# A change to a kernel

A Trainium2 kernel in raw Bass for eight cores. Each change is traced through the code before it is run; then its result is given, and at the end why.

## The inputs

From the reference program:

~~~python
kernel_name = 'mk_seq_preln_d1_jaxref_2048_a7bc33'
def setup_inputs(seed: int = 0):
    np.random.seed(seed)
    _w = jnp.asarray
    def _L0_attn_setup():
        import jax, jax.numpy as jnp
        import numpy as np
        import math
        B, T, D = (2, 2048, 2048)
        H, G, DQ, DV = (16, 4, 128, 128)
        REP = H // G
        ROPE_THETA = 10000.0
        def _rope(x):
            t = x.shape[2]
            inv_freq = 1.0 / ROPE_THETA ** (jnp.arange(0, DQ, 2, dtype=jnp.float32) / DQ)
            freqs = jnp.arange(t, dtype=jnp.float32)[:, None] * inv_freq[None, :]
            freqs = jnp.repeat(freqs, 2, axis=-1)
            cos, sin = (jnp.cos(freqs), jnp.sin(freqs))
            x2 = x.reshape(*x.shape[:-1], DQ // 2, 2)
            rot = jnp.stack([-x2[..., 1], x2[..., 0]], axis=-1).reshape(x.shape)
            return x * cos + rot * sin
        def _alibi(t):
            slopes = 2.0 ** (-jnp.arange(1, H + 1, dtype=jnp.float32) * 8.0 / H)
            pos = jnp.arange(t, dtype=jnp.float32)
            diff = jnp.abs(pos[:, None] - pos[None, :])
            return -diff[None, :, :] * slopes[:, None, None]
        key = jax.random.key(seed)
        ks = jax.random.split(key, 5)
        s = 0.02
        return {'hidden_states': jax.random.normal(ks[0], (B, T, D), jnp.float32), 'Wq': jax.random.normal(ks[1], (D, H * DQ), jnp.float32) * s, 'Wk': jax.random.normal(ks[2], (D, G * DQ), jnp.float32) * s, 'Wv': jax.random.normal(ks[3], (D, G * DV), jnp.float32) * s, 'Wo': jax.random.normal(ks[4], (H * DV, D), jnp.float32) * s, 'bo': jnp.zeros((D,), jnp.float32)}
    _L0_attn_in = _L0_attn_setup()
    def _L0_ffn_setup():
        import jax, jax.numpy as jnp
        import numpy as np
        GROUP_SIZE = 64
        def ternary_quant(w_fp32, g=GROUP_SIZE):
            w = w_fp32.astype(jnp.bfloat16)
            w_g = w.reshape(-1, g)
            scale = jnp.clip(jnp.mean(jnp.abs(w_g), axis=-1, keepdims=True), 1e-08, None)
            q = jnp.clip(jnp.round(w_g / scale), -1, 1)
            w_hat = (q * scale).reshape(w.shape)
            return w + jax.lax.stop_gradient(w_hat - w)
        def rms_norm(x):
            eps = jnp.finfo(x.dtype).eps.astype(jnp.float32)
            xf = x.astype(jnp.float32)
            inv = jax.lax.rsqrt(jnp.mean(xf * xf, axis=-1, keepdims=True) + eps)
            return (xf * inv).astype(x.dtype)
        key = jax.random.key(seed)
        k1, k2, k3 = jax.random.split(key, 3)
        B, S, D = (2, 2048, 2048)
        H = 4 * D
        x = jax.random.normal(k1, (B, S, D), dtype=jnp.float32).astype(jnp.bfloat16)
        w_gate_up = jax.random.normal(k2, (2 * H, D), dtype=jnp.float32) * 0.02
        w_proj = jax.random.normal(k3, (D, H), dtype=jnp.float32) * 0.02
        return {'x': x, 'w_gate_up': w_gate_up, 'w_proj': w_proj}
    _L0_ffn_in = _L0_ffn_setup()
    _d = {
        "L0_attn_hidden_states": _L0_attn_in["hidden_states"],
        "L0_attn_Wq": _L0_attn_in["Wq"],
        "L0_attn_Wk": _L0_attn_in["Wk"],
        "L0_attn_Wv": _L0_attn_in["Wv"],
        "L0_attn_Wo": _L0_attn_in["Wo"],
        "L0_attn_bo": _L0_attn_in["bo"],
        "L0_ffn_w_gate_up": _L0_ffn_in["w_gate_up"],
        "L0_ffn_w_proj": _L0_ffn_in["w_proj"],
    }
    _x0 = _d["L0_attn_hidden_states"]
    _d["L0_attn_hidden_states"] = jax.random.normal(jax.random.fold_in(jax.random.key(seed), 1), (2, 4096, 2048), dtype=_x0.dtype)
    del _x0
    return _d
~~~

## The kernel

This version passes the check below. Parts that the changes do not touch are left out, as marked.

~~~python
import numpy as np
import ml_dtypes
from contextlib import ExitStack
import concourse.bass as bass
import concourse.mybir as mybir
F32 = mybir.dt.float32
BF16 = mybir.dt.bfloat16
AF = mybir.ActivationFunctionType
ALU = mybir.AluOpType
AX = mybir.AxisListType
BF = ml_dtypes.bfloat16
SOFTCAP = 30.0
ROPE_THETA = 10000.0
LN_EPS = 1e-5
RMS_EPS = float(np.finfo(np.float32).eps)
SCALE_MIN = float(np.float32(BF(1e-8)))
T, D, H, G, HFF = 4096, 2048, 16, 4, 8192
DC = D // 128
NT, NCH = T // 128, T // 512
ORDER = (0, 2, 3, 4, 1, 5, 6, 7)
NSTEP = 144
NSLOT = 8
OWN = 128 * NSLOT
GW = G * 128
REP = H // G
# ... lines 26 to 28 left out
NBLK = NB1 + DC * 4
BASE = 16512
KB = 1024
CS = 1.0 / (SOFTCAP * float(np.sqrt(128.0)))
SLOPES = [float(np.float32(2.0) ** np.float32(-(h + 1) * 8.0 / H)) for h in range(H)]
def tiles_of(lane):
    return [lane + 4 * k for k in range(8)] + [t for t in range(NT) if t % 4 != lane]
def quad(b):
    return (b, 8 + 3 * b, 9 + 3 * b, 10 + 3 * b)
def wo_dc(n):
    return n if n < DC else 2 * DC - 1 - n
def wo_slot(n):
    return n % 6 if n < DC else (wo_slot(2 * DC - 1 - n) if n < DC + 6 else wo_slot(n - 6))
def wo_loaded(n):
    return n < DC or n >= DC + 6
def wo_count(n):
    return sum(1 for k in range(n + 1) if wo_loaded(k) and wo_slot(k) == wo_slot(n))
GROUPS = ([(blk, tc) for tc in range(2) for blk in range(4)]
          + [(blk, tc) for blk in range(4, NB1) for tc in range(2)])
def done(blk):
    if blk < 4:
        return 5 + blk
    return 2 * blk + 2 if blk < NB1 else 2 * NB1 + blk - NB1 + 1
def gate_count(blk, tc):
    return blk + 1 + tc if blk >= 4 else 2 * tc + blk // 2 + 1
def up_count(blk, tc):
    return blk + tc if blk >= 5 else 2 * tc + blk // 2 + 1
def chunk_items(ci, kinds):
    return [(kind, ci, i) for kind in kinds for i in range(4)]
ITEMS = (chunk_items(0, "TKV") + [("Q", 0, h) for h in range(8)] + chunk_items(1, "TKV")
         + [("Q", 0, h) for h in range(8, 16)] + chunk_items(2, "TKV") + chunk_items(3, "TKV")
         + chunk_items(4, "TKV") + [("Q", 4, h) for h in range(16)]
         + chunk_items(5, "TKV") + chunk_items(6, "TKV") + chunk_items(7, "TKV"))
NPRE = 32
SHARE = [4, 8, 8]
for n_items, n_steps in ((12, 8), (40, 28), (12, 20), (12, 24)):
    SHARE += [n_items * (i + 1) // n_steps - n_items * i // n_steps for i in range(n_steps)]
SHARE += [0] * (NSTEP - len(SHARE))
STEPS = [(k, g, b) for k in range(NSLOT) for g in range(G) for b in range(k + 1)]
def place(item):
    return ITEMS.index(item)
def ended(item):
    return sum(1 for it in ITEMS[:place(item) + 1] if it[0] != "T")
def roped(item):
    return sum(1 for it in ITEMS[:place(item)] if it[0] in "KQ")
def valued(item):
    return sum(1 for it in ITEMS[:place(item)] if it[0] == "V")
def queried(item):
    return sum(1 for it in ITEMS[:place(item)] if it[0] == "Q")
def first_bank(item):
    return sum(2 if it[0] == "T" else 1 for it in ITEMS[:place(item)])
BANK_USE = [(it, j) for it in ITEMS for j in range(2 if it[0] == "T" else 1)]
def head_place(i, m):
    return 4 * (i + 1) // (m + 1)
def diagonals(n):
    return sum(1 for k, g, b in STEPS[:n + 1] if k == b)
def x_slot(n):
    return n % 4 if n < 8 else n % 2
def x_count(n):
    return sum(1 for m in range(n + 1) if x_slot(m) == x_slot(n))
def x_before(n):
    return max([m for m in range(n) if x_slot(m) == x_slot(n)], default=-1)
def host_inputs(ins):
    x = np.ascontiguousarray(np.asarray(ins["x"], dtype=np.float32))
    inv = (1.0 / ROPE_THETA ** (np.arange(0, 128, 2, dtype=np.float64) / 128))
    split = np.concatenate([np.arange(0, 128, 2), np.arange(1, 128, 2)])
    wk = np.asarray(ins["Wk"], dtype=np.float32).reshape(DC, 128, G, 128)[:, :, :, split]
    wkt = np.ascontiguousarray(wk.transpose(1, 0, 2, 3)).reshape(128, DC * GW)
    wv = np.asarray(ins["Wv"], dtype=np.float32).reshape(DC, 128, GW)
    wvt = np.ascontiguousarray(wv.transpose(1, 0, 2)).reshape(128, DC * GW)
    wq = np.asarray(ins["Wq"], dtype=np.float32).reshape(DC, 128, H, 128)[:, :, :, split]
    wqt = np.ascontiguousarray(wq.transpose(2, 1, 0, 3)).reshape(H * 128, DC * 128)
    abias = np.zeros((128, H * 8), dtype=np.float32)
    for h in range(H):
        for b in range(8):
            abias[:, h * 8 + b] = np.float32(
                np.float64(CS) * np.float64(SLOPES[h]) * (b * -512.0))
    bo_fm = np.ascontiguousarray(np.asarray(ins["bo"], dtype=np.float32).reshape(128, DC))
    wo = np.asarray(ins["Wo"], dtype=np.float32).reshape(H, 128, 128, DC)
    wot = np.ascontiguousarray(wo.transpose(3, 1, 0, 2)).reshape(DC * 128, H * 128)
    w1 = np.asarray(ins["w_gate_up"], dtype=np.float32).reshape(2, 4, 128, 16, 128, 16)
    w1t = w1.transpose(1, 3, 0, 4, 5, 2).reshape(NB1 * 128, D)
    w2 = np.asarray(ins["w_proj"], dtype=np.float32).reshape(128, DC, 4, 128, 16)
    w2t = w2.transpose(1, 2, 3, 4, 0).reshape(DC * 4 * 128, 2048)
    wt = np.concatenate([w1t, w2t], axis=0)
    p = np.arange(128, dtype=np.int64)
    in_maps = []
    for c in range(8):
        b, lane = c // 4, c % 4
        tiles = np.array(tiles_of(lane))
        order = (tiles[:, None] * 128 + p[None, :]).reshape(-1)
        qall = order[:OWN]
        xs = x[b][order, :]
# ... lines 122 to 124 left out
        near = np.array([tiles[t] - tiles[0] for t in quad(0)])
        dist = (128 * near[None, :, None] + p[:, None, None] - p[None, None, :]).reshape(128, 512)
        in_maps.append(dict(
            x_all=xs, wq=wqt, wk=wkt, wv=wvt,
            wo=wot, bo_fm=bo_fm, wt=wt,
            cos_fm=cos_fm, sin_fm=sin_fm,
            ident=np.eye(128, dtype=BF), ones_sq=np.ones((128, 128), dtype=BF),
            blk4=np.kron(np.eye(32, dtype=np.float32), np.ones((4, 4), dtype=np.float32)).astype(BF),
            x_ofm=np.ascontiguousarray(
                xs[:OWN, :].T.reshape(128, DC, OWN).transpose(1, 0, 2)).reshape(D, OWN),
            abias=abias, dist=dist.astype(np.float32), causal=(dist <= 0).astype(BF),
        ))
    return in_maps
def assemble(results):
    out = np.empty((2, T, D), dtype=np.float32)
    for c in range(8):
        b, lane = c // 4, c % 4
        qall = (np.array(tiles_of(lane)[:NSLOT])[:, None] * 128 + np.arange(128)[None, :]).reshape(-1)
        out[b, qall, :] = results[c]["out_fm"].reshape(DC, 128, OWN).transpose(2, 1, 0).reshape(OWN, D)
    return out
SEMS = ("const wkv atab taba tabb xt0 xt1 xt2 xt3 wq0 wq1 wq2 bns bna half vareps rstd lnout ltp levac proj rope vevac "
        "qk stt tanh expo mask pv cevac dcopy recip ctx "
        "wo0 wo1 wo2 wo3 wo4 wo5 xin0 xin1 xin2 xin3 womm wores x1copy x1sq x1stat s2small s2rs ln2 x1store "
        "raw0 raw1 raw2 raw3 wpart wtot wsc wabs wsgn wmask wmul wq grp gate up sq sqmm "
        "r2small r2ln r2rs x1ld0 x1ld1 oscale oadd out0 out1").split()
class Prog:
    pass
def build():
    nc = bass.Bass("TRN2", target_bir_lowering=False)
    P = Prog()
    P.nc = nc
    top = ExitStack()
    EI, EO = "ExternalInput", "ExternalOutput"
    ap = {}
    for n_, sh, dt_, kd in [
        ("x_all", [T, D], F32, EI),
        ("wq", [H * 128, DC * 128], F32, EI), ("wk", [128, DC * GW], F32, EI),
        ("wv", [128, DC * GW], F32, EI), ("wo", [H * 128, D], F32, EI),
        ("bo_fm", [128, DC], F32, EI),
        ("wt", [NBLK * 128, 2048], F32, EI), ("x_ofm", [D, OWN], F32, EI),
        ("cos_fm", [128, T], F32, EI), ("sin_fm", [128, T], F32, EI),
        ("ident", [128, 128], BF16, EI), ("ones_sq", [128, 128], BF16, EI), ("blk4", [128, 128], BF16, EI),
        ("abias", [128, H * 8], F32, EI), ("dist", [128, 512], F32, EI), ("causal", [128, 512], BF16, EI),
        ("out_fm", [D, OWN], F32, EO),
        ("x1s", [D, OWN], F32, "Internal"),
    ]:
        ap[n_] = nc.dram_tensor(n_, sh, dt_, kind=kd).ap()
    P.ap = ap
    P.s = {s: top.enter_context(nc.semaphore(s)) for s in SEMS}
    P.pq = top.enter_context(nc.psum_tensor("pq4", [128, 2048], F32))
    P.p4 = top.enter_context(nc.psum_tensor("pf4t", [128, 512], F32))
    P.p5 = top.enter_context(nc.psum_tensor("pf5t", [128, 512], F32))
    P.p6 = top.enter_context(nc.psum_tensor("pf6t", [128, 512], F32))
    P.p7 = top.enter_context(nc.psum_tensor("pf7t", [128, 512], F32))
    b = {}
    P.b = b
    def at(off, name, shape, dtype):
        b[name] = nc.alloc_sbuf_tensor_at(name, shape, dtype, offset=BASE + off)
        size = shape[1] * (4 if dtype == F32 else 2)
        end = off + (size + 31) // 32 * 32
        assert BASE + end <= 229344, name
        return end
# ... lines 187 to 263 left out
def pf(P, i, tw=512):
    if i < 4:
        return P.pq[:, i * 512: i * 512 + tw]
    return (P.p4, P.p5, P.p6, P.p7)[i - 4][:, 0:tw]
def own(P, name, dc, tc):
    return P.b[name][:, dc * OWN + tc * 512: dc * OWN + tc * 512 + 512]
def key_tile(P, g, st):
    o = (st // 4) * 2048 + g * 512 + (st % 4) * 128
    return P.b["kfm"][:, o:o + 128]
def value_tile(P, st):
    o = (7 - st // 4) * 2048 + (st % 4) * 512
    return P.b["vtm"][:, o:o + 512]
def q_cols(P, k, g):
    o = k * 2048 + g * 512
    return P.b["qctx"][:, o:o + 512]
def ctx_half(P, hc, tc):
    return P.b["qctx"][:, tc * 8192:(tc + 1) * 8192].rearrange("p (k f) -> p k f", f=2048)[:, :, hc * 128:hc * 128 + 128]
def lnfm(P, ci):
    return P.b["lnfm1" if ci == 1 else "lnfm0"]
def probs(P, n, i):
    return P.b[f"pr{n % 2}"][:].rearrange("p (h k q) -> p h k q", h=4, k=4)[:, :, i, :]
def chunk(P, k, c):
    return P.b[f"aw{k % 4}"][:, c * 128:(c + 1) * 128]
def sum_bank(P, k):
    return pf(P, (6 if k < 4 else 4) + k % 2)
def pe_program(e, P):
    s, b, pq = P.s, P.b, P.pq
    ident, ones = b["ident_sb"], b["ones_sq_sb"]
    e.wait_ge(s["const"], 64)
    def wait_bank(u):
        if u >= 2:
            (kind, ci, i), j = BANK_USE[u - 2]
            if kind == "T":
                e.wait_ge(s["levac"], 2 * (4 * ci + i) + j + 1)
            elif kind == "V":
                e.wait_ge(s["vevac"], valued((kind, ci, i)) + 1)
            else:
                e.wait_ge(s["rope"], 4 * roped((kind, ci, i)) + 3)
    def project(item):
        kind, ci, i = item
        u = first_bank(item)
        ln = lnfm(P, ci)
        if kind == "T":
            n = 4 * ci + i
            e.wait_ge(s["lnout"], n + 1)
            for j in range(2):
                wait_bank(u + j)
                tp = pf(P, 6 + (u + j) % 2).bitcast(BF16)
                for c in range(8):
                    m = e.transpose(tp[:, c * 128:(c + 1) * 128],
                                    b[f"ln1tm{n % 2}"][:, (8 * j + c) * 128:(8 * j + c + 1) * 128], ident[:])
                m.then_inc(s["ltp"], 1)
            return
        bank = pf(P, 6 + u % 2)
        wait_bank(u)
        if kind == "Q":
            n = queried(item)
            e.wait_ge(s[f"wq{n % 3}"], 16 * (n // 3 + 1))
            for dc in range(DC):
                m = e.matmul(bank, b[f"wqh{n % 3}"][:, dc * 128:(dc + 1) * 128], ln[:, dc * 512:(dc + 1) * 512],
                             start=(dc == 0), stop=(dc == DC - 1))
        elif kind == "K":
            if i == 0:
                e.wait_ge(s["levac"], 8 * ci + 8)
                e.wait_ge(s["wkv"], 32)
            for dc in range(DC):
                m = e.matmul(bank, b["wkb"][:, dc * GW + i * 128: dc * GW + i * 128 + 128],
                             ln[:, dc * 512:(dc + 1) * 512], start=(dc == 0), stop=(dc == DC - 1))
        else:
            for dc in range(DC):
                m = e.matmul(bank, ln[:, dc * 512 + i * 128: dc * 512 + i * 128 + 128],
                             b["wvb"][:, dc * GW:(dc + 1) * GW], start=(dc == 0), stop=(dc == DC - 1))
        m.then_inc(s["proj"], 1)
    def scores(n):
        k, g, bq = STEPS[n]
        if n:
            e.wait_ge(s["stt"], 4 * n)
        a = 4 if k >= 4 else 0
        e.wait_ge(s["rope"], 4 * roped(("Q", a, 4 * g + 3)) + 4)
        last = max(ORDER.index(st // 4) for st in quad(bq))
        e.wait_ge(s["rope"], 4 * roped(("K", last, g)) + 4)
        for i, st in enumerate(quad(bq)):
            m = e.matmul(pq[:, i * 512:(i + 1) * 512], key_tile(P, g, st), q_cols(P, k, g), start=True, stop=True)
        m.then_inc(s["qk"], 1)
    def weighted(n):
        k, g, bq = STEPS[n]
        if bq == k:
            e.wait_ge(s["mask"], 4 * diagonals(n))
        else:
            e.wait_ge(s["expo"], 4 * n + 4)
        if bq == 0 and n:
            e.wait_ge(s["cevac"], 4 * k + g)
            e.wait_ge(s["dcopy"], 4 * k + g)
        last = max(ORDER.index(st // 4) for st in quad(bq))
        e.wait_ge(s["vevac"], valued(("V", last, 3)) + 1)
        for i, st in enumerate(quad(bq)):
            first, end = bq == 0 and i == 0, bq == k and i == 3
            e.matmul(P.p4[:], value_tile(P, st)[:, g * 128:(g + 1) * 128], probs(P, n, i), start=first, stop=end)
        for i in range(4):
            first, end = bq == 0 and i == 0, bq == k and i == 3
            m = e.matmul(P.p5[:], ones[:], probs(P, n, i), start=first, stop=end)
        m.then_inc(s["pv"], 1)
    for item in ITEMS[:NPRE]:
        project(item)
    scores(0)
    at = NPRE
    for n in range(NSTEP):
        if n + 1 < NSTEP:
            scores(n + 1)
        for item in ITEMS[at:at + SHARE[n]]:
            project(item)
        at += SHARE[n]
        weighted(n)
    e.wait_ge(s["ctx"], 32)
    def block_sum(k):
        e.wait_ge(s["wabs"], k + 1)
        if k == 4:
            e.wait_ge(s["s2small"], 2)
        if k >= 2:
            e.wait_ge(s["wsc"], 2 * (k - 2) + 1)
        for c in range(4):
            m = e.matmul(sum_bank(P, k), b["blk4_sb"][:], b[f"aw{k % 4}"][:, c * 512:(c + 1) * 512],
                         start=(c == 0), stop=(c == 3))
        m.then_inc(s["wtot"], 1)
    def ln2_stat(n):
        tc, dc = divmod(n, DC)
        e.wait_ge(s["x1copy"], n + 1)
        if n == DC:
            e.wait_ge(s["wsc"], 8)
        e.matmul(pf(P, 4 + 2 * tc), b["ones_sq_sb"][:], b[f"x1b{n % 2}"][:], start=(dc == 0), stop=(dc == DC - 1))
        e.wait_ge(s["x1sq"], n + 1)
        e.matmul(pf(P, 5 + 2 * tc), b["ones_sq_sb"][:], b[f"x1q{n % 2}"][:], start=(dc == 0), stop=(dc == DC - 1)
                 ).then_inc(s["x1stat"], 1)
# ... lines 397 to 410 left out
    def square_sum(hc):
        e.wait_ge(s["sq"], hc + 1)
        if hc == 0:
            e.wait_ge(s["s2small"], 6)
        for tc in range(2):
            m = e.matmul(pf(P, 6 + tc), b["ones_sq_sb"][:], b[f"sq{hc % 2}"][:, tc * 512: tc * 512 + 512],
                         start=(hc == 0), stop=(hc == NH2 - 1))
        m.then_inc(s["sqmm"], 1)
    for g, (blk, tc) in enumerate(GROUPS):
        if tc == 0 or blk < 4:
            e.wait_ge(s["wq"], blk + 1)
        if g < 4:
            e.wait_ge(s["wores"], 29 + g)
# ... lines 424 to 442 left out
    for k in range(NB1, NBLK):
        db, sb = divmod(k - NB1, 4)
        e.wait_ge(s["wq"], k + 1)
        if sb == 0:
            if db == 0:
# ... lines 448 to 464 left out
def act_program(e, P):
    s, b = P.s, P.b
    def project(item):
        kind, ci, i = item
        u = first_bank(item)
        if kind == "T":
            n = 4 * ci + i
            if i == 0 and ci >= 2:
                e.wait_ge(s["proj"], ended(ITEMS[place(item) - 1]))
            for j in range(2):
                e.wait_ge(s["ltp"], 2 * n + j + 1)
                e.copy(out=lnfm(P, ci)[:].rearrange("p (dc n) -> p dc n", n=512)
                       [:, 8 * j:8 * j + 8, i * 128:(i + 1) * 128],
                       in_=pf(P, 6 + (u + j) % 2).bitcast(BF16).rearrange("p (k n) -> p k n", n=128)
                       ).then_inc(s["levac"], 1)
        elif kind == "V":
            e.wait_ge(s["proj"], ended(item))
            e.activation(out=value_tile(P, 4 * ORDER[ci] + i), in_=pf(P, 6 + u % 2), func=AF.Copy
                         ).then_inc(s["vevac"], 1)
    def leave(n):
        k, g, bq = STEPS[n]
        e.wait_ge(s["pv"], n + 1)
        e.activation(out=q_cols(P, k, g), in_=P.p4[:], func=AF.Copy).then_inc(s["cevac"], 1)
        if n >= 1:
            e.wait_ge(s["ctx"], 4 * k + g)
        e.activation(out=b["dsb"][:], in_=P.p5[:], func=AF.Copy).then_inc(s["dcopy"], 1)
    for item in ITEMS[:NPRE]:
        project(item)
    e.wait_ge(s["atab"], 48)
    at = NPRE
    for n in range(NSTEP):
        k, g, bq = STEPS[n]
        items = ITEMS[at:at + SHARE[n]]
        at += SHARE[n]
        for h in range(4):
            for i, item in enumerate(items):
                if head_place(i, len(items)) == h:
                    project(item)
            c = (4 * g + h) * 8 + k - bq
            e.wait_ge(s["stt"], 4 * n + h + 1)
            e.activation(out=b[f"u{h}"][:], in_=b[f"u{h}"][:], func=AF.Tanh, scale=CS, bias=b["abias_sb"][:, c:c + 1]
                         ).then_inc(s["tanh"], 1)
            e.wait_ge(s["tanh"], 4 * n + h + 1)
            if n >= 2 and h == 0:
                e.wait_ge(s["pv"], n - 1)
            e.activation(out=b[f"pr{n % 2}"][:, h * 512:(h + 1) * 512], in_=b[f"u{h}"][:], func=AF.Exp, scale=SOFTCAP
                         ).then_inc(s["expo"], 1)
            if h == 1 and n and bq == 0:
                leave(n - 1)
    leave(NSTEP - 1)
    e.wait_ge(s["ctx"], 32)
    def weight_parts(k):
        e.wait_ge(s[f"raw{k % 4}"], 16 * (k // 4 + 1))
        if k >= 4:
            e.wait_ge(s["grp"], done(k - 4))
        e.activation(out=b[f"aw{k % 4}"][:], in_=b[f"raw{k % 4}"][:], func=AF.Abs).then_inc(s["wabs"], 1)
        e.wait_ge(s["wabs"], k + 1)
        e.activation(out=b[f"raw{k % 4}"][:], in_=b[f"raw{k % 4}"][:], func=AF.Sign).then_inc(s["wsgn"], 1)
    def half_rstd(tc):
        e.wait_ge(s["s2small"], 4 * tc + 4)
        e.activation(out=b["smr"][:], in_=b["smv"][:], func=AF.Ln).then_inc(s["s2rs"], 1)
        e.wait_ge(s["s2rs"], 2 * tc + 1)
        e.activation(out=b["smr"][:], in_=b["smr"][:], func=AF.Exp, scale=-0.5).then_inc(s["s2rs"], 1)
    def square(hc):
        e.wait_ge(s["up"], up_count(2 * hc + 1, 1))
        if hc >= 2:
            e.wait_ge(s["sqmm"], hc - 1)
        e.activation(out=b[f"sq{hc % 2}"][:], in_=b["hn"][:, hc * OWN:(hc + 1) * OWN], func=AF.Square
                     ).then_inc(s["sq"], 1)
    for n in range(2 * DC):
# ... lines 535 to 537 left out
        if n >= 2:
            e.wait_ge(s["x1stat"], n - 1)
        e.activation(out=b[f"x1b{n % 2}"][:], in_=x1, func=AF.Copy).then_inc(s["x1copy"], 1)
        e.activation(out=b[f"x1q{n % 2}"][:], in_=x1, func=AF.Square).then_inc(s["x1sq"], 1)
        if n in (3, 6, 9, 12):
            weight_parts(n // 3 - 1)
# ... lines 544 to 546 left out
    for g, (blk, tc) in enumerate(GROUPS):
        if blk % 2 == 0:
            hc = blk // 2
            e.wait_ge(s["grp"], g + 1)
            if hc == 12 and tc == 0:
                e.wait_ge(s["ln2"], 4 * DC)
                e.wait_ge(s["x1store"], 32 * DC)
            e.activation(out=own(P, "hn", hc, tc), in_=pf(P, g % 4), func=AF.Silu).then_inc(s["gate"], 1)
        if tc == 1:
            weight_parts(blk + 4)
            if blk % 2 == 0 and blk >= 2:
                square(blk // 2 - 1)
    for k in range(NB1, NBLK):
        if k == NB1 + 3:
            for tc in range(2):
                rb = b["rbc"][:, tc * 512: tc * 512 + 512]
                e.wait_ge(s["r2small"], tc + 1)
                e.activation(out=rb, in_=rb, func=AF.Ln).then_inc(s["r2ln"], 1)
                e.wait_ge(s["r2ln"], tc + 1)
                e.activation(out=rb, in_=rb, func=AF.Exp, scale=-0.5).then_inc(s["r2rs"], 1)
        if k + 4 < NBLK:
            weight_parts(k + 4)
        if k == NB1:
            square(k // 2 - 1)
def dve_program(e, P):
    s, b = P.s, P.b
    def group_scales(k):
        e.wait_ge(s["wtot"], k + 1)
        e.reduce_sum(b[f"wpart{k % 2}"][:].unsqueeze(2), sum_bank(P, k).rearrange("p (c j) -> p j c", c=4), axis=AX.X
                     ).then_inc(s["wpart"], 1)
        e.wait_ge(s["wpart"], k + 1)
        e.tensor_scalar(b[f"wsc{k % 4}"][:], b[f"wpart{k % 2}"][:], 1.0 / 64, SCALE_MIN, ALU.mult, ALU.max
                        ).then_inc(s["wsc"], 1)
        e.wait_ge(s["wsc"], 2 * k + 1)
        e.tensor_scalar(b[f"wth{k % 4}"][:], b[f"wsc{k % 4}"][:], 0.5, None, ALU.mult).then_inc(s["wsc"], 1)
    def ternary(k):
        a3 = b[f"aw{k % 4}"][:].rearrange("p (c j) -> p c j", c=16)
        e.wait_ge(s["wsc"], 2 * k + 2)
        e.wait_ge(s["wabs"], k + 1)
        e.tensor_tensor(a3, a3, b[f"wth{k % 4}"][:].unsqueeze(1).broadcast_to([128, 16, 128]), ALU.is_gt
                        ).then_inc(s["wmask"], 1)
        e.wait_ge(s["wmask"], k + 1)
        e.tensor_tensor(a3, a3, b[f"wsc{k % 4}"][:].unsqueeze(1).broadcast_to([128, 16, 128]), ALU.mult
                        ).then_inc(s["wmul"], 1)
        e.wait_ge(s["wmul"], k + 1)
        e.wait_ge(s["wsgn"], k + 1)
        e.tensor_mul(b[f"aw{k % 4}"][:], b[f"aw{k % 4}"][:], b[f"raw{k % 4}"][:]).then_inc(s["wq"], 1)
    def x_stats(n):
        x, st, mv = b[f"xt{x_slot(n)}"], b[f"bst{n % 2}"], b[f"mv{n % 4}"]
        e.wait_ge(s[f"xt{x_slot(n)}"], 16 * x_count(n))
        if n >= 2:
            e.wait_ge(s["bna"], n - 1)
        if n >= 4:
            e.wait_ge(s["lnout"], n - 3)
        for c in range(4):
            e.bn_stats(st[:, 6 * c:6 * c + 6], x[:, 512 * c:512 * c + 512]).then_inc(s["bns"], 1)
        e.wait_ge(s["bns"], 4 * n + 4)
        e.bn_aggr(mv[:], st[:]).then_inc(s["bna"], 1)
    def x_normal(n):
        e.wait_ge(s["rstd"], n + 1)
        if n >= 2:
            e.wait_ge(s["ltp"], 2 * (n - 2) + 2)
        e.tensor_scalar(b[f"ln1tm{n % 2}"][:], b[f"xt{x_slot(n)}"][:], b[f"mv{n % 4}"][:, 0:1], b[f"rs{n % 4}"][:],
                        ALU.subtract, ALU.mult).then_inc(s["lnout"], 1)
    def project(item):
        kind, ci, i = item
        if kind == "T":
            n = 4 * ci + i
            if n + 2 < NT:
                x_normal(n + 2)
            if n + 3 < NT:
                x_stats(n + 3)
            return
        if kind == "V":
            return
        r = roped(item)
        c = ORDER[ci]
        cos, sin = (b["cosa"], b["sina"]) if c < 2 else (b["cosb"], b["sinb"])
        ps = pf(P, 6 + first_bank(item) % 2)
        if kind == "K" and i == 0:
            e.wait_ge(s["taba" if c < 2 else "tabb"], 32 * (c + 1 if c < 2 else c - 1))
        e.wait_ge(s["proj"], ended(item))
        if r:
            e.wait_ge(s["rope"], 4 * r)
        e.tensor_tensor(b["rt1"][:], ps, cos[:], ALU.mult).then_inc(s["rope"], 1)
        e.tensor_tensor(b["rt2"][0:64, :], ps[64:128, :], sin[64:128, :], ALU.mult).then_inc(s["rope"], 1)
        e.tensor_tensor(b["rt2"][64:128, :], ps[0:64, :], sin[0:64, :], ALU.mult).then_inc(s["rope"], 1)
        e.wait_ge(s["rope"], 4 * r + 3)
        if kind == "K":
            o = c * 2048 + i * 512
            e.tensor_tensor(b["kfm"][:, o:o + 512], b["rt1"][:], b["rt2"][:], ALU.add).then_inc(s["rope"], 1)
        else:
            q4 = (b["qctx"][:, c * 8192:(c + 1) * 8192].rearrange("p (k f) -> p k f", f=2048)
                  [:, :, i * 128:(i + 1) * 128])
            e.tensor_tensor(q4, b["rt1"][:].rearrange("p (k n) -> p k n", n=128),
                            b["rt2"][:].rearrange("p (k n) -> p k n", n=128), ALU.add).then_inc(s["rope"], 1)
    def shift(n, h):
        k, g, bq = STEPS[n]
        e.wait_ge(s["qk"], n + 1)
        if n:
            e.wait_ge(s["expo"], 4 * n - 3 + h)
        e.scalar_tensor_tensor(b[f"u{h}"][:].rearrange("p (k q) -> p k q", q=128),
                               b["dist_sb"][:].rearrange("p (k q) -> p k q", q=128), SLOPES[4 * g + h],
                               P.pq[:].rearrange("p (k f) -> p k f", f=512)[:, :, h * 128:(h + 1) * 128],
                               ALU.mult, ALU.add).then_inc(s["stt"], 1)
    def divide(n):
        k, g, bq = STEPS[n]
        e.wait_ge(s["dcopy"], 4 * k + g + 1)
        e.reciprocal(b["dsb"][:], b["dsb"][:]).then_inc(s["recip"], 1)
        e.wait_ge(s["recip"], 4 * k + g + 1)
        e.tensor_tensor(q_cols(P, k, g), q_cols(P, k, g), b["dsb"][:], ALU.mult).then_inc(s["ctx"], 1)
    x_stats(0)
    x_normal(0)
    x_stats(1)
    x_normal(1)
    x_stats(2)
    for item in ITEMS[:NPRE]:
        project(item)
    e.wait_ge(s["atab"], 48)
    for h in range(4):
        shift(0, h)
    at = NPRE
    for n in range(NSTEP):
        k, g, bq = STEPS[n]
        items = ITEMS[at:at + SHARE[n]]
        at += SHARE[n]
        for h in range(4):
            for i, item in enumerate(items):
                if head_place(i, len(items)) == h:
                    project(item)
            if bq == k:
                pr = b[f"pr{n % 2}"][:, h * 512:(h + 1) * 512]
                e.wait_ge(s["expo"], 4 * n + h + 1)
                e.tensor_tensor(pr, pr, b["causal_sb"][:], ALU.mult).then_inc(s["mask"], 1)
            if n + 1 < NSTEP:
                shift(n + 1, h)
        if n and bq == 0:
            divide(n - 1)
    divide(NSTEP - 1)
    def half_moments(tc):
        k = 4 * tc
        e.wait_ge(s["x1stat"], DC * (tc + 1))
        if tc:
            e.wait_ge(s["ln2"], 2 * DC)
        e.tensor_scalar(b["smm"][:], pf(P, 4 + 2 * tc), 1.0 / D, None, ALU.mult).then_inc(s["s2small"], 1)
        e.tensor_scalar(b["smv"][:], pf(P, 5 + 2 * tc), 1.0 / D, LN_EPS, ALU.mult, ALU.add).then_inc(s["s2small"], 1)
        e.wait_ge(s["s2small"], k + 1)
        e.tensor_mul(b["smr"][:], b["smm"][:], b["smm"][:]).then_inc(s["s2small"], 1)
        e.wait_ge(s["s2small"], k + 3)
        e.tensor_sub(b["smv"][:], b["smv"][:], b["smr"][:]).then_inc(s["s2small"], 1)
    def normalize(tc, dc):
        i = DC * tc + dc
        e.wait_ge(s["s2rs"], 2 * tc + 2)
        if i >= 2:
            e.wait_ge(s["ln2"], 2 * i - 2)
        e.tensor_tensor(b[f"tmpw{i % 2}"][:], own(P, "x1", dc, tc), b["smm"][:], ALU.subtract).then_inc(s["ln2"], 1)
        e.wait_ge(s["ln2"], 2 * i + 1)
        e.tensor_tensor(own(P, "ln2x", dc, tc), b[f"tmpw{i % 2}"][:], b["smr"][:], ALU.mult).then_inc(s["ln2"], 1)
    for n in range(2 * DC):
        dc, tc = wo_dc(n), n // DC
        if n < DC and n % 4 == 0:
            e.wait_ge(s[f"xin{n // 4}"], 16)
        e.wait_ge(s["womm"], n + 1)
# ... lines 710 to 720 left out
    for dc in range(12, DC):
        normalize(0, dc)
    half_moments(1)
    for dc in range(DC):
        normalize(1, dc)
    def gated(blk, tc):
        h = own(P, "hn", blk // 2, tc)
        g = GROUPS.index((blk, tc))
        e.wait_ge(s["grp"], g + 1)
        e.wait_ge(s["gate"], gate_count(blk - 1, tc))
        e.tensor_mul(h, h, pf(P, g % 4)).then_inc(s["up"], 1)
# ... lines 732 to 734 left out
    for k in range(4, NBLK + 4):
# ... lines 736 to 743 left out
        if k == NB1 + 5:
            e.wait_ge(s["sqmm"], NH2)
            e.wait_ge(s["grp"], done(NB1 - 1))
            for tc in range(2):
                e.tensor_scalar(b["rbc"][:, tc * 512: tc * 512 + 512], pf(P, 6 + tc), 1.0 / HFF, RMS_EPS,
                                ALU.mult, ALU.add).then_inc(s["r2small"], 1)
        if k >= NB1 + 6 and (k - NB1 - 6) % 4 == 0:
            db = (k - NB1 - 6) // 4
            for tc in range(2):
# ... lines 753 to 756 left out
                if n >= 2:
                    e.wait_ge(s[f"out{n % 2}"], 16 * (n // 2))
                e.tensor_tensor(ob[:], pf(P, 2 * (db % 2) + tc), b["rbc"][:, tc * 512: tc * 512 + 512], ALU.mult
                                ).then_inc(s["oscale"], 1)
                e.wait_ge(s[f"x1ld{db % 2}"], 16 * (db // 2 + 1))
                e.wait_ge(s["oscale"], n + 1)
                e.tensor_add(ob[:], ob[:], b[f"x1l{db % 2}"][:, tc * 512: tc * 512 + 512]).then_inc(s["oadd"], 1)
def pool_program(e, P):
    s, b, ap = P.s, P.b, P.ap
    def load_wq(n):
        h = n % H
        if n >= 3:
            e.wait_ge(s["proj"], ended([it for it in ITEMS if it[0] == "Q"][n - 3]))
        e.dma_start(out=b[f"wqh{n % 3}"][:], in_=ap["wq"][h * 128:(h + 1) * 128, :]).then_inc(s[f"wq{n % 3}"], 16)
    def x_rstd(n):
        e.wait_ge(s["bna"], n + 1)
        if n >= 4:
            e.wait_ge(s["lnout"], n - 3)
        e.tensor_scalar(b[f"rs{n % 4}"][:], b[f"mv{n % 4}"][:, 1:2], LN_EPS, None, ALU.add).then_inc(s["vareps"], 1)
        e.wait_ge(s["vareps"], n + 1)
        e.tensor_tensor(b[f"rs{n % 4}"][:], b[f"rs{n % 4}"][:], b["mhalf"][:], ALU.pow).then_inc(s["rstd"], 1)
    e.memset(b["mhalf"][:], -0.5).then_inc(s["half"], 1)
    e.wait_ge(s["half"], 1)
    e.dma_start(out=b["wkb"][:], in_=ap["wk"]).then_inc(s["wkv"], 16)
    x_rstd(0)
    x_rstd(1)
    e.dma_start(out=b["wvb"][:], in_=ap["wv"]).then_inc(s["wkv"], 16)
    x_rstd(2)
    for n in range(3):
        load_wq(n)
    for item in ITEMS:
        kind, ci, i = item
        if kind == "T" and 4 * ci + i + 3 < NT:
            x_rstd(4 * ci + i + 3)
        if kind == "Q" and 1 <= queried(item) < 2 * H - 2:
            load_wq(queried(item) + 2)
    def load_wo(n):
        if n >= 6:
            e.wait_ge(s["womm"], n - 5)
        dc = wo_dc(n)
        e.dma_start(out=b[f"wob{wo_slot(n)}"][:], in_=ap["wo"][dc * 128:(dc + 1) * 128, :]
                    ).then_inc(s[f"wo{wo_slot(n)}"], 16)
    def load_block(k):
        if k >= 4:
            e.wait_ge(s["wq"], k - 3)
        e.dma_start(out=b[f"raw{k % 4}"][:], in_=ap["wt"][k * 128:(k + 1) * 128, :]).then_inc(s[f"raw{k % 4}"], 16)
    e.wait_ge(s["proj"], ended(ITEMS[-1]))
    for n in range(4):
        load_wo(n)
    e.wait_ge(s["ctx"], 32)
    load_block(0)
    load_wo(4)
# ... lines 809 to 820 left out
def sp_program(e, P):
    s, b, ap = P.s, P.b, P.ap
    def load_x(n):
        if x_before(n) >= 0:
            e.wait_ge(s["lnout"], x_before(n) + 1)
        o = 512 * ORDER[n // 4] + 128 * (n % 4)
        e.dma_start(out=b[f"xt{x_slot(n)}"][:], in_=ap["x_all"][o:o + 128, :]).then_inc(s[f"xt{x_slot(n)}"], 16)
    def load_tables(ci):
        c = ORDER[ci]
        tab = "a" if c < 2 else "b"
        if c == 1:
            e.wait_ge(s["rope"], 4 * roped(("Q", 0, H - 1)) + 4)
        if c > 2:
            e.wait_ge(s["rope"], 4 * roped(("K", ORDER.index(c - 1), 3)) + 4)
        e.dma_start(out=b["cos" + tab][:], in_=ap["cos_fm"][:, c * 512:(c + 1) * 512]).then_inc(s["tab" + tab], 16)
        e.dma_start(out=b["sin" + tab][:], in_=ap["sin_fm"][:, c * 512:(c + 1) * 512]).then_inc(s["tab" + tab], 16)
    load_x(0)
    load_x(1)
    for src, dst in [("ident", "ident_sb"), ("blk4", "blk4_sb"), ("ones_sq", "ones_sq_sb"), ("bo_fm", "bo_fm_sb")]:
        e.dma_start(out=b[dst][:], in_=ap[src]).then_inc(s["const"], 16)
    load_x(2)
    load_tables(0)
    load_x(3)
    load_tables(1)
    for src in ("abias", "dist", "causal"):
        e.dma_start(out=b[src + "_sb"][:], in_=ap[src]).then_inc(s["atab"], 16)
    for n in range(4, NT):
        load_x(n)
        if n % 4 == 3 and n > 8:
            load_tables(n // 4)
    def store_out(db, tc):
        n = 2 * db + tc
        e.wait_ge(s["oadd"], n + 1)
        e.dma_start(out=ap["out_fm"][db * 128:(db + 1) * 128, tc * 512: tc * 512 + 512], in_=b[f"obuf{n % 2}"][:]
                    ).then_inc(s[f"out{n % 2}"], 16)
    e.wait_ge(s["ctx"], 32)
    for i in range(4):
        e.dma_start(out=b["x1"][:].rearrange("p (dc n) -> p dc n", n=OWN)[:, 4 * i:4 * i + 4, :],
                    in_=ap["x_ofm"][512 * i:512 * i + 512, :].rearrange("(dc p) n -> p dc n", p=128)
                    ).then_inc(s[f"xin{i}"], 16)
    for n in range(2 * DC):
        dc, tc = wo_dc(n), n // DC
        e.wait_ge(s["wores"], n + 1)
        e.dma_start(out=ap["x1s"][dc * 128:(dc + 1) * 128, tc * 512: tc * 512 + 512], in_=own(P, "x1", dc, tc)
                    ).then_inc(s["x1store"], 16)
    e.wait_ge(s["x1store"], 32 * DC)
    e.wait_ge(s["grp"], done(NB1 - 1))
    for db in range(DC):
        if db >= 2:
            e.wait_ge(s["oadd"], 2 * (db - 1))
        e.dma_start(out=b[f"x1l{db % 2}"][:], in_=ap["x1s"][db * 128:(db + 1) * 128, :]
                    ).then_inc(s[f"x1ld{db % 2}"], 16)
        if db >= 1:
# ... lines 874 to 897 left out
~~~

## The check

Each version is built for the chip and then run in the instruction-level simulator with its race detector on. The run must end, and the outputs must be finite and agree with the reference within bounds. A version can fail by a data race, a semaphore race, a deadlock, NaN or inf, wrong values, a read of memory that it has not written, or a refusal by the build. The simulator fills memory that was never written with NaN and refuses most reads of bytes that still belong to an earlier tile.

## Change 1, to the kernel above

~~~diff
--- before.py
+++ after.py
@@ -55,13 +55,14 @@
     return blk + tc if blk >= 5 else 2 * tc + blk // 2 + 1
 def chunk_items(ci, kinds):
     return [(kind, ci, i) for kind in kinds for i in range(4)]
-ITEMS = (chunk_items(0, "TKV") + [("Q", 0, h) for h in range(8)] + chunk_items(1, "TKV")
-         + [("Q", 0, h) for h in range(8, 16)] + chunk_items(2, "TKV") + chunk_items(3, "TKV")
+ITEMS = (chunk_items(0, "TK") + chunk_items(1, "TK") + chunk_items(0, "V") + chunk_items(1, "V")
+         + [("Q", 0, h) for h in range(16)] + chunk_items(2, "TKV") + chunk_items(3, "TKV")
          + chunk_items(4, "TKV") + [("Q", 4, h) for h in range(16)]
          + chunk_items(5, "TKV") + chunk_items(6, "TKV") + chunk_items(7, "TKV"))
-NPRE = 32
-SHARE = [4, 8, 8]
-for n_items, n_steps in ((12, 8), (40, 28), (12, 20), (12, 24)):
+NPRE = 28
+NFRONT = 4
+SHARE = [4, 4, 4, 12]
+for n_items, n_steps in ((12, 7), (40, 28), (12, 20), (12, 24)):
     SHARE += [n_items * (i + 1) // n_steps - n_items * i // n_steps for i in range(n_steps)]
 SHARE += [0] * (NSTEP - len(SHARE))
 STEPS = [(k, g, b) for k in range(NSLOT) for g in range(G) for b in range(k + 1)]
@@ -78,8 +79,9 @@
 def first_bank(item):
     return sum(2 if it[0] == "T" else 1 for it in ITEMS[:place(item)])
 BANK_USE = [(it, j) for it in ITEMS for j in range(2 if it[0] == "T" else 1)]
-def head_place(i, m):
-    return 4 * (i + 1) // (m + 1)
+def step_items(n):
+    first = NPRE + sum(SHARE[:n])
+    return ITEMS[first:first + SHARE[n]]
 def diagonals(n):
     return sum(1 for k, g, b in STEPS[:n + 1] if k == b)
 def x_slot(n):
@@ -93,7 +95,7 @@
     inv = (1.0 / ROPE_THETA ** (np.arange(0, 128, 2, dtype=np.float64) / 128))
     split = np.concatenate([np.arange(0, 128, 2), np.arange(1, 128, 2)])
     wk = np.asarray(ins["Wk"], dtype=np.float32).reshape(DC, 128, G, 128)[:, :, :, split]
-    wkt = np.ascontiguousarray(wk.transpose(1, 0, 2, 3)).reshape(128, DC * GW)
+    wkt = np.ascontiguousarray(wk.transpose(2, 1, 0, 3)).reshape(G * 128, D)
     wv = np.asarray(ins["Wv"], dtype=np.float32).reshape(DC, 128, GW)
     wvt = np.ascontiguousarray(wv.transpose(1, 0, 2)).reshape(128, DC * GW)
     wq = np.asarray(ins["Wq"], dtype=np.float32).reshape(DC, 128, H, 128)[:, :, :, split]
@@ -142,7 +144,7 @@
         qall = (np.array(tiles_of(lane)[:NSLOT])[:, None] * 128 + np.arange(128)[None, :]).reshape(-1)
         out[b, qall, :] = results[c]["out_fm"].reshape(DC, 128, OWN).transpose(2, 1, 0).reshape(OWN, D)
     return out
-SEMS = ("const wkv atab taba tabb xt0 xt1 xt2 xt3 wq0 wq1 wq2 bns bna half vareps rstd lnout ltp levac proj rope vevac "
+SEMS = ("const wk0 wk1 wk2 wk3 wv atab taba tabb xt0 xt1 xt2 xt3 wq0 wq1 wq2 bns bna half vareps rstd lnout ltp levac proj rope vevac "
         "qk stt tanh expo mask pv cevac dcopy recip ctx "
         "wo0 wo1 wo2 wo3 wo4 wo5 xin0 xin1 xin2 xin3 womm wores x1copy x1sq x1stat s2small s2rs ln2 x1store "
         "raw0 raw1 raw2 raw3 wpart wtot wsc wabs wsgn wmask wmul wq grp gate up sq sqmm "
@@ -158,7 +160,7 @@
     ap = {}
     for n_, sh, dt_, kd in [
         ("x_all", [T, D], F32, EI),
-        ("wq", [H * 128, DC * 128], F32, EI), ("wk", [128, DC * GW], F32, EI),
+        ("wq", [H * 128, DC * 128], F32, EI), ("wk", [G * 128, D], F32, EI),
         ("wv", [128, DC * GW], F32, EI), ("wo", [H * 128, D], F32, EI),
         ("bo_fm", [128, DC], F32, EI),
         ("wt", [NBLK * 128, 2048], F32, EI), ("x_ofm", [D, OWN], F32, EI),
@@ -325,11 +327,14 @@
         elif kind == "K":
             if i == 0:
                 e.wait_ge(s["levac"], 8 * ci + 8)
-                e.wait_ge(s["wkv"], 32)
+            if ci == 0:
+                e.wait_ge(s[f"wk{i}"], 16)
             for dc in range(DC):
-                m = e.matmul(bank, b["wkb"][:, dc * GW + i * 128: dc * GW + i * 128 + 128],
+                m = e.matmul(bank, b["wkb"][:, i * D + dc * 128: i * D + dc * 128 + 128],
                              ln[:, dc * 512:(dc + 1) * 512], start=(dc == 0), stop=(dc == DC - 1))
         else:
+            if ci == 0 and i == 0:
+                e.wait_ge(s["wv"], 16)
             for dc in range(DC):
                 m = e.matmul(bank, ln[:, dc * 512 + i * 128: dc * 512 + i * 128 + 128],
                              b["wvb"][:, dc * GW:(dc + 1) * GW], start=(dc == 0), stop=(dc == DC - 1))
@@ -366,13 +371,13 @@
     for item in ITEMS[:NPRE]:
         project(item)
     scores(0)
-    at = NPRE
     for n in range(NSTEP):
-        if n + 1 < NSTEP:
+        if NFRONT <= n < NSTEP - 1:
             scores(n + 1)
-        for item in ITEMS[at:at + SHARE[n]]:
+        for item in step_items(n):
             project(item)
-        at += SHARE[n]
+        if n < NFRONT:
+            scores(n + 1)
         weighted(n)
     e.wait_ge(s["ctx"], 32)
     def block_sum(k):
@@ -491,26 +496,31 @@
     for item in ITEMS[:NPRE]:
         project(item)
     e.wait_ge(s["atab"], 48)
-    at = NPRE
+    def expo(n, h):
+        e.wait_ge(s["tanh"], 4 * n + h + 1)
+        if n >= 2 and h == 0:
+            e.wait_ge(s["pv"], n - 1)
+        e.activation(out=b[f"pr{n % 2}"][:, h * 512:(h + 1) * 512], in_=b[f"u{h}"][:], func=AF.Exp, scale=SOFTCAP
+                     ).then_inc(s["expo"], 1)
     for n in range(NSTEP):
         k, g, bq = STEPS[n]
-        items = ITEMS[at:at + SHARE[n]]
-        at += SHARE[n]
         for h in range(4):
-            for i, item in enumerate(items):
-                if head_place(i, len(items)) == h:
-                    project(item)
             c = (4 * g + h) * 8 + k - bq
             e.wait_ge(s["stt"], 4 * n + h + 1)
             e.activation(out=b[f"u{h}"][:], in_=b[f"u{h}"][:], func=AF.Tanh, scale=CS, bias=b["abias_sb"][:, c:c + 1]
                          ).then_inc(s["tanh"], 1)
-            e.wait_ge(s["tanh"], 4 * n + h + 1)
-            if n >= 2 and h == 0:
-                e.wait_ge(s["pv"], n - 1)
-            e.activation(out=b[f"pr{n % 2}"][:, h * 512:(h + 1) * 512], in_=b[f"u{h}"][:], func=AF.Exp, scale=SOFTCAP
-                         ).then_inc(s["expo"], 1)
-            if h == 1 and n and bq == 0:
-                leave(n - 1)
+            if h:
+                expo(n, h - 1)
+            elif n > NFRONT:
+                expo(n - 1, 3)
+                for item in step_items(n - 1):
+                    project(item)
+        if n and bq == 0:
+            leave(n - 1)
+        if n <= NFRONT - 1 or n == NSTEP - 1:
+            expo(n, 3)
+            for item in step_items(n):
+                project(item)
     leave(NSTEP - 1)
     e.wait_ge(s["ctx"], 32)
     def weight_parts(k):
@@ -649,12 +659,14 @@
                                b["dist_sb"][:].rearrange("p (k q) -> p k q", q=128), SLOPES[4 * g + h],
                                P.pq[:].rearrange("p (k f) -> p k f", f=512)[:, :, h * 128:(h + 1) * 128],
                                ALU.mult, ALU.add).then_inc(s["stt"], 1)
-    def divide(n):
+    def divide(n, c):
         k, g, bq = STEPS[n]
+        part = b["dsb"][:, c * 128:(c + 1) * 128]
         e.wait_ge(s["dcopy"], 4 * k + g + 1)
-        e.reciprocal(b["dsb"][:], b["dsb"][:]).then_inc(s["recip"], 1)
-        e.wait_ge(s["recip"], 4 * k + g + 1)
-        e.tensor_tensor(q_cols(P, k, g), q_cols(P, k, g), b["dsb"][:], ALU.mult).then_inc(s["ctx"], 1)
+        e.reciprocal(part, part).then_inc(s["recip"], 1)
+        if c == 3:
+            e.wait_ge(s["recip"], 4 * (4 * k + g) + 4)
+            e.tensor_tensor(q_cols(P, k, g), q_cols(P, k, g), b["dsb"][:], ALU.mult).then_inc(s["ctx"], 1)
     x_stats(0)
     x_normal(0)
     x_stats(1)
@@ -665,24 +677,25 @@
     e.wait_ge(s["atab"], 48)
     for h in range(4):
         shift(0, h)
-    at = NPRE
     for n in range(NSTEP):
         k, g, bq = STEPS[n]
-        items = ITEMS[at:at + SHARE[n]]
-        at += SHARE[n]
+        if n < NFRONT:
+            for item in step_items(n):
+                project(item)
         for h in range(4):
-            for i, item in enumerate(items):
-                if head_place(i, len(items)) == h:
-                    project(item)
+            if n >= 2 and STEPS[n - 1][2] == 0:
+                divide(n - 2, h)
             if bq == k:
                 pr = b[f"pr{n % 2}"][:, h * 512:(h + 1) * 512]
                 e.wait_ge(s["expo"], 4 * n + h + 1)
                 e.tensor_tensor(pr, pr, b["causal_sb"][:], ALU.mult).then_inc(s["mask"], 1)
             if n + 1 < NSTEP:
                 shift(n + 1, h)
-        if n and bq == 0:
-            divide(n - 1)
-    divide(NSTEP - 1)
+        if n >= NFRONT:
+            for item in step_items(n):
+                project(item)
+    for h in range(4):
+        divide(NSTEP - 1, h)
     def half_moments(tc):
         k = 4 * tc
         e.wait_ge(s["x1stat"], DC * (tc + 1))
@@ -777,17 +790,24 @@
         e.tensor_tensor(b[f"rs{n % 4}"][:], b[f"rs{n % 4}"][:], b["mhalf"][:], ALU.pow).then_inc(s["rstd"], 1)
     e.memset(b["mhalf"][:], -0.5).then_inc(s["half"], 1)
     e.wait_ge(s["half"], 1)
-    e.dma_start(out=b["wkb"][:], in_=ap["wk"]).then_inc(s["wkv"], 16)
+    def load_wk(g):
+        e.dma_start(out=b["wkb"][:, g * D:(g + 1) * D], in_=ap["wk"][g * 128:(g + 1) * 128, :]
+                    ).then_inc(s[f"wk{g}"], 16)
     x_rstd(0)
     x_rstd(1)
-    e.dma_start(out=b["wvb"][:], in_=ap["wv"]).then_inc(s["wkv"], 16)
+    load_wk(0)
+    load_wk(1)
     x_rstd(2)
-    for n in range(3):
-        load_wq(n)
+    load_wk(2)
+    load_wk(3)
     for item in ITEMS:
         kind, ci, i = item
         if kind == "T" and 4 * ci + i + 3 < NT:
             x_rstd(4 * ci + i + 3)
+            if ci == 0 and i == 1:
+                e.dma_start(out=b["wvb"][:], in_=ap["wv"]).then_inc(s["wv"], 16)
+            if ci == 0 and i >= 1:
+                load_wq(i - 1)
         if kind == "Q" and 1 <= queried(item) < 2 * H - 2:
             load_wq(queried(item) + 2)
     def load_wo(n):
@@ -834,17 +854,18 @@
             e.wait_ge(s["rope"], 4 * roped(("K", ORDER.index(c - 1), 3)) + 4)
         e.dma_start(out=b["cos" + tab][:], in_=ap["cos_fm"][:, c * 512:(c + 1) * 512]).then_inc(s["tab" + tab], 16)
         e.dma_start(out=b["sin" + tab][:], in_=ap["sin_fm"][:, c * 512:(c + 1) * 512]).then_inc(s["tab" + tab], 16)
-    load_x(0)
-    load_x(1)
+    for n in range(4):
+        load_x(n)
     for src, dst in [("ident", "ident_sb"), ("blk4", "blk4_sb"), ("ones_sq", "ones_sq_sb"), ("bo_fm", "bo_fm_sb")]:
         e.dma_start(out=b[dst][:], in_=ap[src]).then_inc(s["const"], 16)
-    load_x(2)
     load_tables(0)
-    load_x(3)
+    e.wait_ge(s["wk2"], 16)
+    for n in range(4, 8):
+        load_x(n)
     load_tables(1)
     for src in ("abias", "dist", "causal"):
         e.dma_start(out=b[src + "_sb"][:], in_=ap[src]).then_inc(s["atab"], 16)
-    for n in range(4, NT):
+    for n in range(8, NT):
         load_x(n)
         if n % 4 == 3 and n > 8:
             load_tables(n // 4)
~~~

### Trace

1. Hunks in order.
 - `ITEMS`, `NPRE = 28`, `NFRONT = 4`, `SHARE`: projection order, and which step carries which item.
 - `step_items` replaces `head_place`.
 - `wkt` becomes [G*128, D], one row block per key head; the DRAM shape of `wk` follows.
 - `SEMS`: `wkv` is replaced by `wk0..wk3` and `wv`.
 - PE: K and V waits, the `wkb` column index, and `scores(n + 1)` after the items when n < 4.
 - ACT: `expo` trails tanh by one head; items and `leave` move.
 - DVE: `divide` is cut into four parts of `dsb` and delayed by a step; items come first when n < 4, last otherwise.
 - Pool: `wk` loads by head, `wv` and `wq` loads later.
 - SP: x loads 0..3 first, then a wait on `wk2`.

2. Item counts. TK of chunk 0 (8), TK of chunk 1 (8), V (4 + 4) and Q (16) give 40. Items 0..27 end at Q head 3. Step 0 has heads 4..7, step 1 heads 8..11, step 2 heads 12..15. Step 3 has 12 items: the whole `chunk_items(2, "TKV")`. Then 12 over steps 4..10, 40 over 11..38, 12 over 39..58 and 12 over 59..82. The sum is 28 + 24 + 76 = 128, the length of `ITEMS`.

3. Are keys and queries ready for scores? `quad(0)` is tiles 0, 8, 9, 10, so ci 0 and 1. `quad(1)` reaches chunk 3, ci 2, first used at n=5; PE projects ci 2 at step 3 and issues `scores(5)` at step 4. `quad(2)` first appears at n=14 and needs ci 3, ended at step 10. k=4 starts at n=40, and its Q items end by step 38. `quad(5)` at n=65 and `quad(6)` at n=90 follow steps 58 and 82. The order suits PE.

4. Key weights. Column `i * D + dc * 128` of `wkb` receives row block i of `wk`, and `transpose(2, 1, 0, 3)` puts (g, p, dc, j) there, which matches. Each K item at ci 0 waits `wk{i}` >= 16, with one DMA per semaphore. The first V item waits `wv` >= 16. Do the `wvb` and `wkb` transfers share a count? They do not; that closes.

5. SP start. `e.wait_ge(s["wk2"], 16)` needs Pool's `load_wk(2)`, after `x_rstd(2)`, which needs `bna` 3. DVE reaches `x_stats(2)` from x tiles 0..2, already requested, and `const` and `load_tables(0)` were issued before the wait. No circle arises there.

6. ACT exp coverage. n=0..3: `expo(n, 0..2)` trail inside the loop and `expo(n, 3)` follows it. n=4: `elif n > NFRONT` is false, and `expo(4, 3)` comes at n=5, h=0, with `step_items(4)`. n=143: `expo(142, 3)` at h=0, then `expo(143, 3)` after the loop. Each (n, h) occurs once, in order, so the counts on `expo` still mean what `shift` assumes.

7. `divide`. `recip` rises by 4 per pair, and the wait before the multiply is `4 * (4 * k + g) + 4`: 4 for the first, 64·2 = 128 for the thirty-second pair. The call is `divide(n - 2, h)` when `STEPS[n - 1][2] == 0`. Steps 0..3 all have b = 0, so pair 0 is divided at DVE step 2, pair 1 at DVE step 3, pair 2 at step 4. The increment of `ctx` comes at h = 3.

8. Does `leave` still meet its `ctx`? It does `e.wait_ge(s["ctx"], 4 * k + g)` before writing `dsb`. Step 1: `leave(0)` has no such wait. Step 2: `leave(1)` needs `ctx` >= 1, placed after `expo(2, 2)`, that is `expo` = 11. DVE step 2 first projects Q heads 12..15, which need only PE (their banks are released by DVE's own `rope`). At h=0..2 the masks need `expo` 9, 10, 11 and `shift(3, h)` needs `qk` 4. PE reaches `scores(3)` after its Q items, `weighted(1)` having needed `mask` 8 and `cevac`/`dcopy` 1 from `leave(0)`. At h=3 `divide(0, 3)` precedes the mask that needs `expo` 12. So `ctx` becomes 1 and `leave(1)` goes on.

9. Now ACT step 3. `STEPS[3]` is (0, 3, 0), so after the head loop `leave(2)` runs. `weighted(2)` on PE needs `mask` 12, `cevac` 2 and `dcopy` 2, all available once `leave(1)` and `expo(2, 3)` have passed, so `pv` reaches 3. Then `leave(2)` waits `ctx` >= 4·0 + 2 = 2. The second `ctx` increment is that of `divide(1, 3)`, at DVE step 3, h=3.

10. DVE step 3. n=3 < `NFRONT`, so `for item in step_items(n): project(item)` comes before the head loop. The items are T, K, V of ci 2. T items do normalisation; `x_normal(n + 2)` waits `ltp` of tile n. For T(2,1), n = 9, that is `x_normal(11)` with `ltp` >= 20, tile 9's transposes. Even past these, K(2,0) does `e.wait_ge(s["proj"], ended(item))`, so PE must finish K(2,0).

11. PE step 3. After `weighted(2)` it projects the same items before `scores(4)`. T(2,0) can use banks released by the last Q items. T(2,1) meets `wait_bank(u)` with `BANK_USE[u - 2]` = T(2,0), so it waits `levac` >= 2·8 + 0 + 1 = 17. Chunks 0 and 1 gave 16. K(2,0) would wait `levac` >= 24.

12. Who raises `levac` to 17? Only ACT's `project` of T(2,0), in `step_items(3)`. At n = 3 that stands under `if n <= NFRONT - 1`, after `leave(n - 1)` and `expo(n, 3)`. ACT's stream is in order, and it stands at `leave(2)` waiting for `ctx` 2.

13. The circle: ACT waits `ctx` 2 from DVE's `divide(1, 3)`; DVE sits before it in the ci 2 items, at the latest on `proj` of K(2,0) and already on `ltp` 20 of tile 9; PE waits `levac` 17 from ACT. Is there another increment of `ctx`? In the printed lines it rises only in `divide`, and the first pair alone has been counted. The left-out ACT lines lie outside this loop. The circle is fixed by program order, not by timing.

14. Remaining places before that point. `u{h}` is rewritten by `shift(n + 1, h)` only after `expo` 4n + 1 + h. `leave` rewrites `dsb` only after `ctx`. `lnfm0` is refilled for ci 2 only after `proj` of the prior item, Q(0,15). Pool's `load_wq` 0..2 fill fresh slots, and later ones wait on `proj`. None of these gives an earlier race.

15. Forecast: the three streams stop for ever at step 3, on every schedule, with `ctx` at 1, `levac` at 16 and PE at T(2,1). No race was found ahead of it, so a deadlock should be the first failure.

Verdict before the run: it deadlocks (chance of passing: 3 in 100).

### Result

The version deadlocked.

~~~text
DeadlockException: Deadlock detected!
simulate(): machine quiescent with 5 timeline(s) still parked — deadlock:
  Core 0: DVE waits for PE, PE waits for ACT, ACT waits for DVE.
  Core 0: DVE is stuck at I-18332 (EventSemaphore, just before kernel.py:619): ltp (Sem122) is 18 and must be >= 20. PE I-943 (Matmult, kernel.py:315) would add 1, but comes 8 instructions after I-935, where PE is stuck; 45 more instructions would add to it.
  Core 0: PE is stuck at I-935 (EventSemaphore, just before kernel.py:315): levac (Sem123) is 16 and must be >= 17. ACT I-13757 (TensorCopy, kernel.py:481) would add 1, but comes 6 instructions after I-13751, where ACT is stuck; 47 more instructions would add to it.
  Core 0: ACT is stuck at I-13751 (EventSemaphore, just before kernel.py:495): ctx (Sem136) is 1 and must be >= 2. DVE I-18420 (TensorTensor, kernel.py:669) would add 1, but comes 88 instructions after I-18332, where DVE is stuck; 30 more instructions would add to it.
  Core 0: SP is stuck at I-25314 (EventSemaphore, just before kernel.py:847): lnout (Sem121) is 11 and must be >= 12. DVE I-18333 (TensorScalarPtr, kernel.py:619) would add 1, but comes 1 instruction after I-18332, where DVE is stuck; 20 more instructions would add to it.
  Core 0: PL is stuck at I-24719 (EventSemaphore, just before kernel.py:788): bna (Sem117) is 12 and must be >= 13. DVE I-18342 (BNStatsAggregate, kernel.py:614) would add 1, but comes 10 instructions after I-18332, where DVE is stuck; 19 more instructions would add to it.
~~~

## Trying a fix

Step 13 found this circle: ACT holds at `ctx` 1 of 2, DVE at `ltp` 18 of 20, PE at `levac` 16 of 17. The new order in ACT, `leave(n - 1)` before `step_items(n)`, sets it off. ACT's items must come first at the front steps.

~~~diff
--- before.py
+++ after.py
@@ -516,10 +516,10 @@
                 for item in step_items(n - 1):
                     project(item)
-        if n and bq == 0:
-            leave(n - 1)
         if n <= NFRONT - 1 or n == NSTEP - 1:
             expo(n, 3)
             for item in step_items(n):
                 project(item)
+        if n and bq == 0:
+            leave(n - 1)
     leave(NSTEP - 1)
     e.wait_ge(s["ctx"], 32)
~~~

ACT's chunk 2 items need only `ltp` and `proj`, which PE reaches after `weighted(2)`, already fed by `leave(1)`. DVE then ends its items and `divide(1, 3)` gives `ctx` 2. At step 4, `leave(3)` needs `ctx` 3, given in DVE's head loop before its items. `expo(n, 3)` needs no `leave`. No count moves. The remaining risk is a fault past step 3, above all an overlap of buffers in the left-out allocation. Chance of passing: 88 in 100.

The patched version passed the check.

The passing run confirms that the circle is gone and that no second fault stood behind it; the patched version was not run on a chip. The patch cures the fault. It gives up the early emptying of `P.p4` and `P.p5` at steps 1 to 3, now behind `expo(n, 3)` and the items. "ACT's items must come first" is too strong: by the printed waits DVE could instead run `divide(n - 2, c)` before its front items.

## Why change 1 failed

The rule: where engines wait on one another in program order, no item ahead of a release may need, directly or through other engines, work that stands behind a wait for that release. In the kernel before the change, `divide(n - 1)` closed the step in which `leave(n - 1)` ran, ahead of the next step's items in DVE's stream.

A chip would hang too: the waits are real semaphore waits in each engine's program order. The hang page of the Trainium skill names an unsatisfiable set of waits as a cause of hangs.

The trace in hindsight. The forecast was right, for the right cause. Steps 9 to 13 decided it, and the message bears them out.

Step 13 put DVE "at the latest on `proj`" and "already on `ltp` 20": the message shows that it stopped at `ltp`. SP and Pool wait downstream of DVE and are not part of the circle.

Recounted: 128 items, `recip` 128 for the last pair, `expo` 11 before `leave(1)`, `levac` 16 after two chunks.

No second fault was named, and the patched version showed none. The parts of steps 3, 6 and 7 that lie past the stop rested on code reading; the passing run agrees with them. Step 13 mentions left-out ACT lines; they stand after the loop in which ACT is stuck, so nothing rests on them.

To carry over. When a release such as `divide` is delayed by a step and queued work is moved to the front of the step, walk each engine's stream through the last early step (here n = 3, with the next chunk's items) and check that no item before the release needs, directly or through another engine, work that stands behind a wait for it.
